# A change to a kernel

A Trainium2 kernel in raw Bass. Each change is traced through the code before it is run; then its result is given, and at the end why.

## The inputs

From the reference program:

~~~python
kernel_name = 'mk_macaron_d1_jaxref_r4_77d11f'
_drawn_inputs = setup_inputs
def setup_inputs(seed: int=0):
    np.random.seed(seed)
    _w = jnp.asarray
    def _L0_attn_setup():
        import jax, jax.numpy as jnp
        import numpy as np
        D_MODEL = 512
        N_HEAD = 16
        HEAD_DIM = D_MODEL // N_HEAD
        SCALE = 1.0 / HEAD_DIM ** 0.5
        key = jax.random.key(seed)
        kx, kq, kk, kv, ko = jax.random.split(key, 5)
        std = 1.0 / np.sqrt(D_MODEL)
        return {'x': jax.random.normal(kx, (2, 512, D_MODEL), dtype=jnp.float32), 'w_q': jax.random.normal(kq, (D_MODEL, D_MODEL), dtype=jnp.float32) * std, 'w_k': jax.random.normal(kk, (D_MODEL, D_MODEL), dtype=jnp.float32) * std, 'w_v': jax.random.normal(kv, (D_MODEL, D_MODEL), dtype=jnp.float32) * std, 'w_o': jax.random.normal(ko, (D_MODEL, D_MODEL), dtype=jnp.float32) * std}
    _L0_attn_in = _L0_attn_setup()
    def _L0_ffn_setup():
        import jax, jax.numpy as jnp
        import numpy as np
        @jax.custom_vjp
        def ste_sign(x):
            return jnp.sign(x)
        def _ste_fwd(x):
            return (jnp.sign(x), None)
        def _ste_bwd(_, g):
            return (g,)
        ste_sign.defvjp(_ste_fwd, _ste_bwd)
        D_MODEL = 512
        D_HIDDEN = 2048
        key = jax.random.key(seed)
        k_x, k_up, k_dn = jax.random.split(key, 3)
        x = jax.random.normal(k_x, (2, 512, D_MODEL), dtype=jnp.float32)
        up_weight = jax.random.normal(k_up, (D_HIDDEN, D_MODEL), dtype=jnp.float32) * 0.02
        down_weight = jax.random.normal(k_dn, (D_MODEL, D_HIDDEN), dtype=jnp.float32) * 0.02
        up_scale = jnp.ones((D_HIDDEN,), dtype=jnp.float32)
        down_scale = jnp.ones((D_MODEL,), dtype=jnp.float32)
        output_scale = jnp.ones((1,), dtype=jnp.float32)
        return {'x': x, 'up_weight': up_weight, 'down_weight': down_weight, 'up_scale': up_scale, 'down_scale': down_scale, 'output_scale': output_scale}
    _L0_ffn_in = _L0_ffn_setup()
    _d = {'L0_attn_x': _L0_attn_in['x'], 'L0_attn_w_q': _L0_attn_in['w_q'], 'L0_attn_w_k': _L0_attn_in['w_k'], 'L0_attn_w_v': _L0_attn_in['w_v'], 'L0_attn_w_o': _L0_attn_in['w_o'], 'L0_ffn_up_weight': _L0_ffn_in['up_weight'], 'L0_ffn_down_weight': _L0_ffn_in['down_weight'], 'L0_ffn_up_scale': _L0_ffn_in['up_scale'], 'L0_ffn_down_scale': _L0_ffn_in['down_scale'], 'L0_ffn_output_scale': _L0_ffn_in['output_scale']}
    _x0 = _d['L0_attn_x']
    _d['L0_attn_x'] = jax.random.normal(jax.random.fold_in(jax.random.key(seed), 1), (2, 2048, 512), dtype=_x0.dtype)
    del _x0
    return _d
def setup_inputs(seed=0):
    import zlib
    import numpy as np
    out = dict(_drawn_inputs(seed))
    spreads = {'L0_ffn_up_scale': (1.0, 0.2), 'L0_ffn_down_scale': (1.0, 0.2)}
    factors = {'L0_attn_w_q': 8.0, 'L0_attn_w_k': 8.0, 'L0_attn_w_v': 8.0, 'L0_attn_w_o': 8.0}
    for name, (base, spread) in spreads.items():
        noise = np.random.default_rng([zlib.crc32(name.encode()), seed]).standard_normal(out[name].shape)
        drawn = base * np.exp(spread * noise) if base else spread * noise
        out[name] = jnp.asarray(drawn.astype(out[name].dtype))
    for name, factor in factors.items():
        out[name] = (out[name] * factor).astype(out[name].dtype)
    return out
~~~

## The kernel

This version passes the check below. Parts that the changes do not touch are left out, as marked.

~~~python
import concourse.bass as bass
from concourse import mybir
from contextlib import ExitStack
F32 = mybir.dt.float32
F32R = mybir.dt.float32r
ALU = mybir.AluOpType
ACT = mybir.ActivationFunctionType
AX = mybir.AxisListType
P = 128
BATCH, SEQ, D, HID = 2, 2048, 512, 2048
TOK = BATCH * SEQ
HEADS, HD = 16, 32
SCALE = 1.0 / HD ** 0.5
EPS = 1e-5
CH = 512
NCH = TOK // CH
DT = D // P
# ... lines 18 to 20 left out
NH = BATCH * HEADS
# ... lines 22 to 25 left out
OUT_AT, HID_HI_AT, HID_LO_AT, INV_B_AT, X0_AT, RAW_AT = 80, 88, 96, 104, 112, 120
# ... lines 27 to 34 left out
def chunk(ap, n):
    return ap[:, :, n * CH:(n + 1) * CH]
class Chip:
# ... lines 38 to 40 left out
    def sb(self, name, at, shape, dt=F32):
        return self.nc.alloc_sbuf_tensor_at(name, shape, dt, offset=BASE + int(at * KIB))
    def sem(self, name):
        return self.ctx.enter_context(self.nc.semaphore(name))
NV, NA = 18, 4
# ... lines 46 to 48 left out
class Norm:
    def __init__(self, c, ones_mean):
# ... lines 51 to 55 left out
        self.cent, self.work = c.sb("norm_cent", CENT_AT, [P, DT, CH]), c.sb("norm_work", WORK_AT, [P, DT, CH])
# ... lines 57 to 59 left out
    def vector(self, dve, k, N, x, lo, hi):
        if k < 5:
            self.centre(dve, k, N, x)
        elif deferred(N):
            if k < 7:
                self.split_centred(dve, k - 5, N, lo, hi)
            elif k < 11:
                self.square_sums(dve, k - 7, N, k)
            else:
                self.invert(dve, k - 11, N, k, 2 if k == 15 else 0)
        elif k < 9:
            self.square_sums(dve, k - 5, N, k)
        elif k < 14:
            self.invert(dve, k - 9, N, k)
        else:
            self.scale_and_split(dve, k - 14, N, lo, hi)
    def centre(self, dve, k, N, x):
        nc, pair = self.nc, self.work[:, 0:2, :]
        if k < 4 and NV * N + k > 0:
            dve.wait_ge(self.dve, NV * N + k)
# ... lines 80 to 92 left out
    def split_centred(self, dve, i, N, lo, hi):
        h = HALF[i]
        dve.wait_ge(self.act, N * NA + 1 + i)
        self.nc.vector.tensor_tensor(lo[:, h, :], self.cent[:, h, :], f32(hi[:, h, :]), ALU.subtract).then_inc(self.dve, 1)
    def square_sums(self, dve, i, N, done):
# ... lines 98 to 101 left out
        else:
            dve.wait_ge(self.dve, NV * N + done)
# ... lines 104 to 110 left out
    def invert(self, dve, i, N, done, more=0):
        nc, inv, tmp = self.nc, self.inverse[N % 2], self.sum
        if i > 1:
            dve.wait_ge(self.dve, NV * N + done)
# ... lines 115 to 127 left out
    def scale_and_split(self, dve, i, N, lo, hi):
        nc, h = self.nc, HALF[i % 2]
        if i == 0:
            dve.wait_ge(self.dve, NV * N + 14)
# ... lines 132 to 134 left out
        else:
            dve.wait_ge(self.act, N * NA + i + 1)
            ins = nc.vector.tensor_tensor(lo[:, h, :], self.work[:, h, :], f32(hi[:, h, :]), ALU.subtract)
        ins.then_inc(self.dve, 1)
    def vector_first(self, dve, st):
        nc, x, work = self.nc, st.x[0], self.work
        for h, loaded in ((0, st.first_half), (1, st.loaded[0])):
            dve.wait_ge(loaded, 16)
# ... lines 143 to 151 left out
        for h in range(2):
            dve.wait_ge(self.act, 1 + h)
            ins = nc.vector.tensor_tensor(st.lo[0][:, HALF[h], :], self.cent[:, HALF[h], :], f32(st.hi[0][:, HALF[h], :]), ALU.subtract)
            ins.then_inc(self.dve, 2 - h)
    def vector_first_squares(self, dve):
# ... lines 157 to 164 left out
    def scalar_first(self, act, st):
        for h in range(2):
            act.wait_ge(self.first, 3 + h)
            self.nc.scalar.activation(st.hi[0][:, HALF[h], :], self.cent[:, HALF[h], :], ACT.Copy).then_inc(self.act, 1 + h)
# ... lines 169 to 171 left out
    def vector_high_and_square(self, dve, N, lo, hi):
        dve.wait_ge(self.dve, NV * N + 5)
        self.nc.vector.tensor_copy(hi, self.cent[:]).then_inc(self.act, 2)
        for i in range(2):
            self.split_centred(dve, i, N, lo, hi)
        self.nc.vector.tensor_tensor(self.work[:], self.cent[:], self.cent[:], ALU.mult).then_inc(self.act, 1)
    def scalar(self, act, k, N, hi):
        nc = self.nc
        if deferred(N):
            act.wait_ge(self.dve, N * NV + (12 if k == 3 else 5))
            step = (2, 3, 0, 1)[k]
            src = self.cent
        else:
            act.wait_ge(self.dve, N * NV + (5, 10, 15, 16)[k])
            step, src = k, self.work
        if step == 0:
            ins = nc.scalar.activation(self.work[:], self.cent[:], ACT.Square)
        elif step == 1:
            ins = nc.scalar.activation(self.sum[:], self.var[:], ACT.Sqrt)
        else:
            h = HALF[step - 2]
            ins = nc.scalar.activation(hi[:, h, :], src[:, h, :], ACT.Copy)
        ins.then_inc(self.act, 1)
    def tensor(self, pe, k, N):
        nc = self.nc
        pe.wait_ge(self.dve, N * NV + (4, 11 if deferred(N) else 9)[k])
        out = (self.mean_ps, self.var_ps)[k]
        nc.tensor.matmul(out[:], self.ones[:], self.sum_hi[:], start=True, stop=False)
        nc.tensor.matmul(out[:], self.ones[:], self.sum_lo[:], start=False, stop=True).then_inc(self.pe, 1)
# ... lines 201 to 214 stand in the diff
    def wait_loaded(self, eng, N):
        eng.wait_ge(self.loaded[N % 2], 16 * (N // 2 + 1))
# ... lines 217 to 223 stand in the diff
    def __init__(self, c, tag, up_raw, down_raw, order, stages, stage_of):
        self.order = order
        self.nc, self.up_raw, self.down_raw = c.nc, up_raw, down_raw
        self.up = c.sb(f"{tag}_up_w", BIG_AT, [P, 4, DT, CH], F32R)
        self.down = c.sb(f"{tag}_down_w", BIG_AT + 32, [P, HT, D], F32R)
        self.stages, self.stage_of = stages, stage_of
        self.loaded = [c.sem(f"{tag}_sign_loaded{i}") for i in range(len(stages))]
# ... lines 231 to 236 left out
    def wait_loaded(self, eng, q):
        eng.wait_ge(self.loaded[self.stage_of[q]], 16 * (len(self.before(q)) + 1))
    def load(self, sp, q):
        i = self.stage_of[q]
        if self.before(q):
            self.wait_made(sp, self.before(q)[-1])
        if q < 4:
            sp.dma_start(self.stages[i][:], self.up_raw[:, :, q * CH:(q + 1) * CH]).then_inc(self.loaded[i], 16)
        else:
            sp.dma_start(self.stages[i][:], self.down_raw[:, 4 * (q - 4):4 * (q - 3), :]).then_inc(self.loaded[i], 16)
# ... lines 247 to 264 left out
class HeadOut:
    def __init__(self, c, att, sums_scr, inv_all):
        self.nc, self.att, self.sums_scr, self.inv_all = c.nc, att, sums_scr, inv_all
        self.raw, self.total = c.sb("head_raw", HEAD_AT, [P, CH]), c.sb("head_total", HEAD_AT + 2, [P, CH])
        self.tot_t, self.inv_t = c.sb("head_tot_t", HEAD_AT + 4.75, [P, KT]), c.sb("head_inv_t", HEAD_AT + 4.8125, [P, KT])
# ... lines 270 to 305 left out
class OProj:
    def __init__(self, c, st, att, wo, inv_all):
        self.nc, self.st, self.att, self.wo, self.inv_all = c.nc, st, att, wo, inv_all
        self.raw = c.sb("op_raw", RAW_AT, [P, DT, CH])
        early = (c.sb("op_inv_first", LO0_AT, [P, DT, CH]), c.sb("op_inv_second", OUT_AT, [P, DT, CH]))
        inv_b = c.sb("op_inv_b", INV_B_AT, [P, DT, CH])
        self.inv = [early[0], early[1]] + [inv_b] * (NCH - 2)
        self.loaded, self.scaled = c.sem("op_loaded"), c.sem("op_scaled")
        self.hi_done, self.lo_done = c.sem("op_hi_done"), c.sem("op_lo_done")
        self.ready, self.added = c.sem("op_ready"), c.sem("op_added")
    def bank(self, t):
        return (self.st.norm.mean_ps, self.st.norm.var_ps)[t % 2]
    def load(self, sp, m):
        if m > 0:
            sp.wait_ge(self.lo_done, m)
        sp.dma_start(self.raw[:], chunk(self.att, m)).then_inc(self.loaded, 16)
        per = P // HD
        for i in range(per):
            src = self.inv_all[i::per, m * CH:(m + 1) * CH]
            sp.dma_start(self.inv[m][i * HD:(i + 1) * HD, :, :],
                         src.unsqueeze(0).to_broadcast([HD, DT, CH])).then_inc(self.loaded, 16)
    def pool_scale(self, pool, m):
        pool.wait_ge(self.loaded, OP_LOADS * (m + 1))
        self.nc.gpsimd.tensor_tensor(flat(self.raw[:]), flat(self.raw[:]), flat(self.inv[m][:]), ALU.mult).then_inc(self.scaled, 1)
    def pool_split_lo(self, pool, m):
        pool.wait_ge(self.hi_done, m + 1)
        self.nc.gpsimd.tensor_tensor(flat(self.st.lo[m % 2][:]), flat(self.raw[:]), flat(f32(self.st.hi[m % 2][:])),
                                     ALU.subtract).then_inc(self.lo_done, 1)
    def scale(self, dve, m):
        dve.wait_ge(self.loaded, OP_LOADS * (m + 1))
        self.nc.vector.tensor_tensor(self.raw[:], self.raw[:], self.inv[m][:], ALU.mult).then_inc(self.scaled, 1)
    def split_hi(self, act, m):
        act.wait_ge(self.scaled, m + 1)
        self.nc.scalar.activation(self.st.hi[m % 2][:], self.raw[:], ACT.Copy).then_inc(self.hi_done, 1)
    def split_lo(self, dve, m):
        dve.wait_ge(self.hi_done, m + 1)
        self.nc.vector.tensor_tensor(self.st.lo[m % 2][:], self.raw[:], f32(self.st.hi[m % 2][:]),
                                     ALU.subtract).then_inc(self.lo_done, 1)
    def product(self, pe, m, t, steps=range(STEPS)):
        parts = (self.st.hi[m % 2], self.st.lo[m % 2])
# ... lines 346 to 360 left out
class Ffn:
    def __init__(self, c, tag, N0, st, signs, x_out, vecs, oproj=None):
        self.nc, self.N0, self.st, self.signs, self.x_out, self.vecs, self.oproj = c.nc, N0, st, signs, x_out, vecs, oproj
        self.hid_hi = c.sb(f"{tag}_hid_hi", HID_HI_AT, [P, RING, CH], F32R)
        self.hid_lo = c.sb(f"{tag}_hid_lo", HID_LO_AT, [P, RING, CH], F32R)
        self.hid = c.sb(f"{tag}_hid", HID_AT, [P, RAW, CH])
# ... lines 367 to 370 left out
        self.scaled, self.out_done = c.sem(f"{tag}_scaled"), c.sem(f"{tag}_out_done")
        self.last_ready, self.last_out = c.sem(f"{tag}_last_ready"), c.sem(f"{tag}_last_out")
    def steps(self, n):
        if self.oproj is None and n == NCH - 1:
# ... lines 375 to 385 stand in the diff
        if n == NCH - 2:
            return ({6: (0, 1, 2, 3), 8: (4,), 9: (5, 6, 7, 8), 10: (9,), 11: (10,), 12: (11, 12, 13), 13: (14, 15), 15: (16, 17)},
                    {8: (0,), 11: (1,), 13: (2, 3)}, {8: 0, 11: 1}, 2)
# ... lines 389 to 392 left out
    def store(self, sp, n):
        sp.dma_start(chunk(self.x_out, n), self.st.out[:]).then_inc(self.st.stored, 16)
    def in_pieces(self, n):
        return self.oproj is not None and n == NCH - 1
    def store_pieces(self, sp, n):
        for dt in range(DT):
            sp.wait_ge(self.last_out, dt + 1)
            sp.dma_start(chunk(self.x_out, n)[:, dt, :], self.st.out[:, dt, :]).then_inc(self.st.stored, 16)
    def vector(self, dve, n, late={}, last_step=None):
        nc, st, N, oproj = self.nc, self.st, self.N0 + n, self.oproj
        dve_at, _, _, add_at = self.steps(n)
        for ht in range(HT):
# ... lines 405 to 409 left out
            if ht in late:
                late[ht](dve)
            if oproj and n + 2 < NCH and ht == 7:
                oproj.scale(dve, n + 2)
            if self.ahead(n):
# ... lines 415 to 420 left out
                for k in dve_at.get(ht, ()):
                    st.vector_norm(dve, k, N + 1)
# ... lines 423 to 428 left out
        if N % NCH or self.oproj:
            dve.wait_ge(st.stored, 16 * (n + (NCH if self.oproj else 0)))
        x, down = st.x[N % 2], self.vecs["down"]
        if deferred(N):
            dve.wait_ge(st.norm.dve, NV * N + NV)
            for dt in range(DT):
                nc.vector.scalar_tensor_tensor(st.out[:, dt, :], self.down_ps[dt][:], down[:, dt:dt + 1],
                                               st.norm.inverse[N % 2][:], ALU.mult, ALU.mult).then_inc(self.scaled, 1)
            dve.wait_ge(self.scaled, DT * (n + 1))
# ... lines 438 to 446 left out
    def scalar(self, act, n, make_at=None, late={}):
        nc, st, N, oproj = self.nc, self.st, self.N0 + n, self.oproj
        act_at = self.steps(n)[1]
        for ht in range(HT):
            act.wait_ge(self.up_ready, n * HT + ht + 1)
            if n * HT + ht >= RAW:
                act.wait_ge(self.hid_ready, n * HT + ht + 1 - RAW)
            nc.scalar.activation(self.hid[:, ht % RAW, :], self.up_ps[ht % 2][:], ACT.Relu, scale=self.vecs["up"][:, ht:ht + 1])
            if n * HT + ht >= RING:
                act.wait_ge(self.hid_used, n * HT + ht + 1 - RING)
            nc.scalar.activation(self.hid_hi[:, ht % RING, :], self.up_ps[ht % 2][:], ACT.Relu,
                                 scale=self.vecs["up"][:, ht:ht + 1]).then_inc(self.up_read, 1)
            for step in late.get(ht, ()):
                step(act)
            if make_at and ht in make_at:
                self.signs.make(act, make_at[ht])
            if self.ahead(n):
                for k in act_at.get(ht, ()):
# ... lines 465 to 471 stand in the diff
            if ht < HT:
                if n * HT + ht >= 2:
                    pe.wait_ge(self.up_read, n * HT + ht - 1)
                if n == 0 and ht % 4 == 0:
                    signs.wait_made(pe, ht // 4)
                for dt in range(DT):
                    if ht == 0 and dt % 2 == 0:
                        st.wait_half(pe, N, dt // 2)
                    for i, part in enumerate((st.hi, st.lo)):
                        ins = nc.tensor.matmul(self.up_ps[ht % 2][:], signs.up[:, ht // 4, dt, ht % 4 * P:(ht % 4 + 1) * P],
                                               part[N % 2][:, dt, :], start=(dt == 0 and i == 0),
                                               stop=(dt == DT - 1 and i == 1))
# ... lines 484 to 490 stand in the diff
            h = ht - LAG
            if h >= 0:
                if h == 0 and n > 0:
                    pe.wait_ge(self.scaled, DT * n)
                if h == 0 and free:
                    free(pe)
                if n == 0 and h % 4 == 0:
                    signs.wait_made(pe, 4 + h // 4)
                pe.wait_ge(self.hid_ready, n * HT + h + 1)
                for dt in range(DT):
                    for i, part in enumerate((self.hid_hi, self.hid_lo)):
                        ins = nc.tensor.matmul(self.down_ps[dt][:], signs.down[:, h, dt * P:(dt + 1) * P],
                                               part[:, h % RING, :], start=(h == 0 and i == 0),
                                               stop=(h == HT - 1 and i == 1))
                    if h == HT - 1 and self.in_pieces(n):
                        ins.then_inc(self.last_ready, 1)
                if h < HT - 1 or not self.in_pieces(n):
                    ins.then_inc(self.hid_used, 1)
            if ht in pe_at and oproj and self.ahead(n):
                st.norm.tensor(pe, pe_at[ht], N + 1)
NT, QR = 12, 4
# ... lines 512 to 515 left out
class Qkv:
    def __init__(self, c, st, w_st, qk_parts, v_scr):
        self.nc, self.st, self.w_st, self.qk_parts, self.v_scr, self.N0 = c.nc, st, w_st, qk_parts, v_scr, NCH
        self.w_hi, self.w_lo = c.sb("qkv_w_hi", BIG_AT, [P, 3, DT, D], F32R), c.sb("qkv_w_lo", BIG_AT + 24, [P, 3, DT, D], F32R)
        self.o_hi, self.o_lo = c.sb("qkv_o_hi", BIG_AT + 48, [P, QR, CH], F32R), c.sb("qkv_o_lo", BIG_AT + 56, [P, QR, CH], F32R)
        self.o_v = c.sb("qkv_o_v", RAW_AT, [P, QR, CH])
        self.out_ps = c.bank[4:8]
        self.w_loaded, self.w_rounded, self.w_split = c.sem("qkv_w_loaded"), c.sem("qkv_w_rounded"), c.sem("qkv_w_split")
# ... lines 524 to 531 stand in the diff
            sp.dma_start(self.w_st[w][:], raw[w]).then_inc(self.w_loaded, 16)
    def all_stored(self, eng, n):
        for s in range(QR):
            eng.wait_ge(self.stored[s], PER_O * n)
    def store(self, sp, n, t):
        s = t % QR
        if t < 8:
            sp.wait_ge(self.qk_read, 8 * n + t + 1)
            rows = slice((t % 4) * P, (t % 4 + 1) * P)
            for part, src in ((0, self.o_hi), (1, self.o_lo)):
                dst = self.qk_parts[t // 4][part][rows, n * CH:(n + 1) * CH]
                sp.dma_start(dst, f32(src[:, s, :])).then_inc(self.stored[s], 16)
        else:
            sp.wait_ge(self.v_read, 4 * n + t - 8 + 1)
            row = n * CH + (t - 8) * P
            sp.dma_start(self.v_scr[row:row + P, :], self.o_v[:, s, :]).then_inc(self.stored[s], 16)
    def slot_free(self, eng, n, t):
        if PER_O * n + BEFORE[t // 4] > 0:
            eng.wait_ge(self.stored[t % QR], PER_O * n + BEFORE[t // 4])
# ... lines 551 to 559 left out
    def vector(self, dve, n, t):
        s = t % QR
        if t < 8:
            dve.wait_ge(self.act_read, n * 8 + t + 1)
            self.nc.vector.tensor_tensor(self.o_lo[:, s, :], self.out_ps[s][:], f32(self.o_hi[:, s, :]),
                                         ALU.subtract).then_inc(self.qk_read, 1)
        if n < NCH - 1:
            for k in self.DVE_AT.get(t, ()):
                self.st.vector_norm(dve, k, self.N0 + n + 1)
    def scalar(self, act, n, t):
        s = t % QR
        act.wait_ge(self.out_ready, n * NT + t + 1)
        self.slot_free(act, n, t)
        if t < 8:
            self.nc.scalar.activation(self.o_hi[:, s, :], self.out_ps[s][:], ACT.Copy).then_inc(self.act_read, 1)
        else:
            self.nc.scalar.activation(self.o_v[:, s, :], self.out_ps[s][:], ACT.Copy).then_inc(self.v_read, 1)
        if n < NCH - 1:
            for k in self.ACT_AT.get(t, ()):
                self.st.scalar_norm(act, k, self.N0 + n + 1)
    def tensor(self, pe, n, t, between=None):
        st, N = self.st, self.N0 + n
        w, parts = (self.w_hi, self.w_lo), (st.hi[N % 2], st.lo[N % 2])
        which, i = t // 4, t % 4
        if n == 0 and (which == 0 or i == 0):
            pe.wait_ge(self.w_split, i + 1 if which == 0 else DT + which)
        if t >= QR:
            pe.wait_ge(self.qk_read, 8 * n + t - QR + 1)
        elif n > 0:
            pe.wait_ge(self.v_read, 4 * (n - 1) + t + 1)
        for dt in range(DT):
            if t == 0 and dt % 2 == 0:
                st.wait_half(pe, N, dt // 2)
            for a, b in PARTS3:
                if which < 2:
                    left, right = w[a][:, which, dt, i * P:(i + 1) * P], parts[b][:, dt, :]
                else:
                    left, right = parts[b][:, dt, i * P:(i + 1) * P], w[a][:, which, dt, :]
                ins = self.nc.tensor.matmul(self.out_ps[t % QR][:], left, right,
                                            start=(dt == 0 and (a, b) == (0, 0)),
                                            stop=(dt == DT - 1 and (a, b) == (1, 0)))
            if dt == 1 and between:
                between(pe)
        ins.then_inc(self.out_ready, 1)
        if n < NCH - 1 and t in self.PE_AT:
            st.norm.tensor(pe, self.PE_AT[t], N + 1)
# ... lines 606 to 645 left out
class Attention:
    def __init__(self, c, qk_parts, v_scr, head_out, ident, ones_sum):
        self.nc, self.qk_parts, self.v_scr, self.head_out, self.ident, self.ones_sum = c.nc, qk_parts, v_scr, head_out, ident, ones_sum
        self.q_st = [c.sb(f"att_q{i}", at, [P, SEQ], F32R) for i, at in enumerate((OUT_AT, HID_LO_AT, X0_AT))]
        self.k_st = [c.sb(f"att_k{i}", at, [P, SEQ], F32R) for i, at in enumerate((HID_HI_AT, INV_B_AT, RAW_AT))]
        self.v_st = [c.sb(f"att_v{i}", at, [P, KT, HD]) for i, at in enumerate((HID_AT + 2, HID_AT, INV_AT))]
        self.prob = [c.sb(f"att_p{i}", BIG_AT + 8 * i, [P, SEQ]) for i in range(PR)]
        self.acc = [c.sb(f"att_acc{i}", at, [P, SEQ]) for i, at in enumerate((CENT_AT, HI1_AT))]
        self.dma_acc = [[c.sb(f"att_dma_acc{i}_{x}", at, [P, SEQ]) for x, at in enumerate(ats)]
                        for i, ats in enumerate(((WORK_AT, SUM_AT), (LO1_AT, X1_AT)))]
        self.row_max = [c.sb(f"att_row_max{i}", HEAD_AT + 4 + 0.25 * i, [P, KT, QC]) for i in range(2)]
        self.neg_max = c.sb("att_neg_max", HEAD_AT + 4.5, [P, KT])
        self.neg_hi, self.neg_lo = c.sb("att_neg_hi", HEAD_AT + 5, [KT, P], F32R), c.sb("att_neg_lo", HEAD_AT + 5.5, [KT, P], F32R)
        self.m_ps, self.s_ps, self.o_ps = c.bank[0:4], c.bank[4:7], c.bank[7]
        self.loaded = [c.sem(f"att_loaded{i}") for i in range(NB)]
        self.ones_set = c.sem("att_ones_set")
# ... lines 662 to 671 left out
    def load(self, sp, X):
        b, row, col = X % NB, X % HEADS * HD, X // HEADS * SEQ
        for which, st in ((0, self.q_st[b]), (1, self.k_st[b])):
            for i, part in enumerate(((0, 0, 1), (0, 1, 0))[which]):
                sp.dma_start(f32(st[i * HD:(i + 1) * HD, :]),
                             self.qk_parts[which][part][row:row + HD, col:col + SEQ]).then_inc(self.loaded[b], 16)
        sp.dma_start(self.v_st[b][:], self.v_scr[col:col + SEQ, row:row + HD].rearrange("(t p) d -> p t d", p=P)
                     ).then_inc(self.loaded[b], 16)
# ... lines 680 to 687 left out
    def set_ones(self, b):
        self.nc.gpsimd.memset(f32(self.k_st[b][KQ:KM, :]), 1.0).then_inc(self.ones_set, 1)
# ... lines 690 to 714 left out
    def join_chains(self, pool, H):
# ... lines 716 to 719 left out
        first, second = self.dma_acc[H % 2]
        pool.sem_inc(self.move_begun, 1)
        self.nc.gpsimd.dma_start(first[:], second[:], accum_op=ALU.add).then_inc(self.chains_joined, 16)
# ... lines 723 to 793 left out
    def first_maxima(self, pe, n):
        T = n // UNITS
        if n % UNITS == 0:
            pe.wait_ge(self.loaded[T], PER)
# ... lines 798 to 823 left out
    def sums(self, pe, H):
        out, first, last = self.sums_bank(H), not direct(H), not chains_joined(H)
        pe.wait_ge(self.summed, all_adds(H))
        for q in range(QC):
            rows = slice(q * HD, (q + 1) * HD)
            self.nc.tensor.matmul(out[rows, :], self.ones_sum[:], self.acc[H % 2][:, q * CH:(q + 1) * CH], start=first, stop=False)
        for x in range(CHAINS if last else 1):
            if last:
                pe.wait_ge(self.dma_summed[x], 16 * all_moves(H, x))
            else:
                pe.wait_ge(self.chains_joined, 16 * (H + 1))
            for q in range(QC):
                rows = slice(q * HD, (q + 1) * HD)
                ins = self.nc.tensor.matmul(out[rows, :], self.ones_sum[:], self.dma_acc[H % 2][x][:, q * CH:(q + 1) * CH],
                                            start=False, stop=(x == CHAINS - 1 or not last))
        ins.then_inc(self.t_ready, 1)
# ... lines 840 to 851 left out
    def tensor_group(self, pe, H, u, beside=None):
# ... lines 853 to 855 left out
        for kt in range(G * u, G * u + G):
            T = H + 1 + (kt + LEAD) // KT
            if kt == KT - LEAD and T < NH:
                pe.wait_ge(self.loaded[T % NB], PER * (T // NB + 1))
# ... lines 860 to 871 left out
            if kt >= 0:
                self.out_tile(pe, H, kt)
            elif H > 0:
                self.out_tile(pe, H - 1, KT + kt)
# ... lines 876 to 888 stand in the diff
    with ctx:
        def const(n, shape, dt=F32):
            return ctx.enter_context(nc.sbuf_tensor(n, shape, dt))
        def dram(n, shape, dt=F32):
            return nc.dram_tensor(n, shape, dt, kind="Internal").ap()
        x1 = dram("x_after_ffn", [P, DT, TOK])
        qk_parts = [[dram(f"{n}_{part}", [D, TOK]) for part in ("hi", "lo")] for n in ("q", "k")]
# ... lines 896 to 905 left out
        st = Stream(c, ones_mean)
        norm = st.norm
        w_st = [c.sb(f"qkv_raw{w}", at, [P, DT, D]) for w, at in enumerate((WO_AT, WO_AT + 8, RAW_AT))]
        order1, order2 = (0, 4, 1, 5, 2, 6, 3, 7), (0, 1, 4, 5, 2, 6, 3, 7)
        signs1 = Signs(c, "ffn1", upT, downT, order1, w_st, {0: 0, 4: 1, 1: 2, 5: 0, 2: 1, 6: 2, 3: 0, 7: 1})
        ffn1 = Ffn(c, "ffn1", 0, st, signs1, x1, vecs)
        qkv = Qkv(c, st, w_st, qk_parts, v_scr)
        wo = [c.sb(f"wo_{part}", WO_AT + 8 * i, [P, DT, D], F32R) for i, part in enumerate(("hi", "lo"))]
        wo_raw = c.sb("wo_raw", HI0_AT, [P, DT, D])
        wo_loaded, wo_done = c.sem("wo_loaded"), c.sem("wo_done")
        head_out = HeadOut(c, att_scr, sums_scr, inv_all)
        att = Attention(c, qk_parts, v_scr, head_out, ident, ones_sum)
        oproj = OProj(c, st, att_scr.rearrange("(t p) n -> p t n", p=P), wo, inv_all)
        stage2 = (c.sb("sign_stage", HID_HI_AT, [P, DT, CH]), st.out, norm.cent, norm.work)
        signs2 = Signs(c, "ffn2", upT, downT, order2, stage2, {0: 0, 4: 0, 1: 1, 5: 1, 3: 1, 7: 1, 2: 2, 6: 3})
        ffn2 = Ffn(c, "ffn2", 2 * NCH, st, signs2, outT, vecs, oproj)
        LAST = NH - 1
        MAKE1 = {0: 4, 1: 1, 3: 5, 5: 2, 7: 6, 9: 3, 11: 7}
        MAKE2 = {2: 5, 4: 2, 5: 6, 7: 3, 10: 7}
        with nc.Block() as block:
            @block.sync
            def _(sp):
                st.load_first(sp, xT)
                signs1.load(sp, order1[0])
# ... lines 930 to 932 left out
                for q in order1[1:4]:
                    signs1.load(sp, q)
                st.load(sp, 1, xT)
                for q in order1[4:]:
                    signs1.load(sp, q)
                for q in order1[-3:]:
                    signs1.wait_made(sp, q)
                qkv.load_weights(sp, (w_qT, w_kT, w_vT))
                for n in range(NCH):
# ... lines 942 to 950 stand in the diff
                    if n < NCH - 2:
                        sp.wait_ge(norm.dve, NV * (NCH + n + 1))
                        st.load(sp, NCH + n + 2, x1)
                    for t in range(NT):
                        qkv.store(sp, n, t)
                        if n == 4 and t == 2:
                            qkv.all_stored(sp, 4)
                            sp.wait_ge(att.ones_set, 2)
                            att.load(sp, 0)
                        if n == 4 and t == 6:
                            att.load(sp, 1)
                        if (n, t) == FIRST_TURN:
                            att.max_rows(sp, 0)
                qkv.all_stored(sp, NCH)
                for H in range(NH):
                    if H > 0:
                        att.head_free(sp, H)
                    if H + 2 < NH:
                        att.load(sp, H + 2)
                    if H == 0:
                        sp.dma_start(wo_raw[:], w_oT).then_inc(wo_loaded, 16)
                    if H == LAST - 1:
                        oproj.load(sp, 0)
                        st.load(sp, 2 * NCH, x1)
                    if H == LAST:
                        signs2.load(sp, 0)
                        oproj.load(sp, 1)
                    if H > 0:
                        head_out.store_out(sp, H - 1)
                    if H == LAST:
                        sp.wait_ge(oproj.scaled, 2)
                        signs2.load(sp, 1)
                    if H > 0:
                        head_out.move_sums(sp, H - 1)
                    if H < LAST:
# ... lines 986 to 988 left out
                signs2.load(sp, 4)
                sp.wait_ge(att.t_ready, NH)
                st.load(sp, 2 * NCH + 1, x1)
                signs2.load(sp, 5)
                head_out.store_out(sp, LAST)
                sp.wait_ge(norm.dve, NV * 2 * NCH + 9)
                signs2.load(sp, 2)
                signs2.load(sp, 6)
                head_out.move_sums(sp, LAST)
                oproj.load(sp, 2)
                signs2.load(sp, 3)
                head_out.store_inverse(sp, LAST)
                signs2.load(sp, 7)
                sp.wait_ge(head_out.out_stored, 16 * QC * NH)
                sp.wait_ge(head_out.inv_stored, 16 * NH)
                for n in range(NCH):
                    if 1 <= n < NCH - 2:
                        oproj.load(sp, n + 2)
                    if ffn2.in_pieces(n):
                        ffn2.store_pieces(sp, n)
                        continue
                    sp.wait_ge(ffn2.out_done, n + 1)
                    if n < NCH - 2:
                        st.load(sp, 2 * NCH + n + 2, x1)
                    ffn2.store(sp, n)
                sp.wait_ge(st.stored, 16 * (2 * NCH + DT - 1))
            @block.gpsimd
            def _(pool):
                nc.gpsimd.memset(f32(ones_mean[:]), 1.0 / D)
                nc.gpsimd.memset(ones_sum[:], 1.0)
                nc.gpsimd.memset(ident[:], 0.0).then_inc(const_set, 1)
                pool.wait_ge(const_set, 1)
# ... lines 1021 to 1028 stand in the diff
                for H in range(NH):
                    for kt in range(KT):
                        if 0 < H < LAST and kt == 0:
                            att.join_chains(pool, H - 1)
# ... lines 1033 to 1036 left out
                        if H == LAST - 1 and kt == 7:
                            oproj.pool_scale(pool, 0)
                        if H == LAST - 1 and kt == 9:
                            oproj.pool_split_lo(pool, 0)
                        if H == LAST and kt == 5:
# ... lines 1042 to 1045 left out
            def _(dve):
                norm.vector_first(dve, st)
# ... lines 1048 to 1050 left out
                def norm_steps(N, *steps):
                    def run(e):
                        for k in steps:
                            st.vector_norm(e, k, N)
                    return run
# ... lines 1056 to 1068 stand in the diff
                    for t in range(NT):
                        for b in range(FIRST_AT.get((n, t), 0)):
                            att.first_block(dve, FIRST_FROM[n, t] + b)
                        qkv.vector(dve, n, t)
                        if n == 0 and t in LATE_SPLIT:
                            qkv.split_lo_weights(dve, LATE_SPLIT[t])
                        if (n, t) == (FIRST_TURN[0], FIRST_TURN[1] - 1):
                            att.negate(dve, 0)
                        if (n, t) == FIRST_TURN:
                            att.rows_out(dve, 0, att.m_ps[2])
                for H in range(NH):
                    for kt in range(KT):
                        att.vector_tile(dve, H, kt)
                        if H == LAST - 1 and kt == 15:
                            st.wait_loaded(dve, 2 * NCH)
                            oproj.add(dve, 0, 0)
                        if H == LAST and kt in (1, 3, 5):
                            oproj.add(dve, 0, (kt + 1) // 2)
                        if H == LAST and kt == 6:
                            dve.wait_ge(oproj.added, DT)
                            dve.wait_ge(att.t_ready, LAST)
                            for k in range(5):
                                st.vector_norm(dve, k, 2 * NCH)
                            norm.vector_high_and_square(dve, 2 * NCH, st.lo[0][:], st.hi[0][:])
                            for k in range(7, 12):
                                st.vector_norm(dve, k, 2 * NCH)
# ... lines 1095 to 1098 left out
                def then_late(e):
                    head_out.invert(e, LAST)
                for n in range(NCH):
                    late = {1: first_late, 4: norm_steps(2 * NCH, 12), 5: norm_steps(2 * NCH, 13, 14, 15), 6: then_late}
                    ffn2.vector(dve, n, late if n == 0 else {})
            @block.scalar
            def _(act):
                signs1.make(act, 0)
                norm.scalar_first(act, st)
                act.wait_ge(const_loaded, 48)
# ... lines 1109 to 1115 stand in the diff
                act.wait_ge(ffn1.hid_used, NCH * HT)
                for i in (DT, DT + 1):
                    qkv.round_weights(act, i)
                for n in range(NCH):
                    for t in range(NT):
                        qkv.scalar(act, n, t)
                for H in range(NH):
                    for kt in range(KT):
                        att.scalar_tile(act, H, kt)
                        if H == 1 and kt == 8:
                            act.wait_ge(qkv.w_split, len(W_PARTS))
                            act.wait_ge(wo_loaded, 16)
                            nc.scalar.activation(flat(wo[0][:]), flat(wo_raw[:]), ACT.Copy).then_inc(wo_done, 1)
                        if H == LAST - 1 and kt == 10:
# ... lines 1130 to 1134 left out
                head_out.copy_out(act, LAST, att.o_ps)
                signs2.wait_made(act, 4)
                def sums_late(e):
                    e.wait_ge(att.t_ready, NH)
                    head_out.copy_sums(e, LAST, att.sums_bank(LAST))
                def split_late(e):
                    oproj.split_hi(e, 1)
# ... lines 1142 to 1148 stand in the diff
            def _(pe):
                pe.wait_ge(const_set, 2)
                norm.tensor(pe, 0, 0)
                for n in range(NCH):
                    ffn1.tensor(pe, n)
# ... lines 1154 to 1161 stand in the diff
                                att.first_maxima(e, first + b)
                        qkv.tensor(pe, n, t, between)
                        for b in range(count // 2, count):
                            att.first_maxima(pe, first + b)
                        if (n, t) == FIRST_TURN:
                            att.transpose_max(pe, 0, att.m_ps[2])
                pe.wait_ge(qkv.qk_read, 8 * NCH)
                pe.wait_ge(qkv.v_read, 4 * NCH)
                for H in range(NH):
                    for u in range(NG):
                        def beside(i):
                            t = u + 1 if H == LAST else 0
                            first = (H, u, i) == (LAST - 1, NG - 1, 0)
# ... lines 1175 to 1177 left out
                            if (H, u, i) == (LAST, 0, 0):
                                pe.wait_ge(att.neg_dve, NEG * NH)
                            if (H, u) == (LAST - 1, NG - 1) or (H == LAST and u < 3):
                                oproj.product(pe, 0, t, range(STEPS * i // 8, STEPS * (i + 1) // 8))
                            if (H, u, i) == (LAST, 4, 3):
                                norm.tensor(pe, 0, 2 * NCH)
                            if (H, u, i) == (LAST, 7, 3):
                                norm.tensor(pe, 1, 2 * NCH)
# ... lines 1186 to 1199 stand in the diff
    from concourse import bacc
    from concourse.bass_utils import run_bass_kernel_spmd
    def tiles(a):
# ... lines 1203 to 1224 left out
~~~

## The check

Each version is built for the chip and then run in the instruction-level simulator with its race detector on. The run must end, and the outputs must be finite and agree with the reference within bounds. A version can fail by a data race, a semaphore race, a deadlock, NaN or inf, wrong values, a read of memory that it has not written, or a refusal by the build. The simulator fills memory that was never written with NaN and refuses most reads of bytes that still belong to an earlier tile.

## Change 1, to the kernel above

~~~diff
--- before.py
+++ after.py
@@ -201,14 +201,17 @@
 class Stream:
     def __init__(self, c, ones_mean):
         self.x = [c.sb(f"x{i}", at, [P, DT, CH]) for i, at in enumerate((X0_AT, X1_AT))]
+        self.second = c.sb("x_second_of_attention", INV_B_AT, [P, DT, CH])
         self.out = c.sb("x_out", OUT_AT, [P, DT, CH])
         self.hi = [c.sb(f"hi{i}", at, [P, DT, CH], F32R) for i, at in enumerate((HI0_AT, HI1_AT))]
         self.lo = [c.sb(f"lo{i}", at, [P, DT, CH], F32R) for i, at in enumerate((LO0_AT, LO1_AT))]
         self.norm = Norm(c, ones_mean)
         self.loaded = [c.sem(f"x_loaded{i}") for i in range(2)]
         self.stored, self.first_half = c.sem("x_stored"), c.sem("x_first_half")
+    def input(self, N):
+        return self.second if N == NCH + 1 else self.x[N % 2]
     def load(self, sp, N, src):
-        sp.dma_start(self.x[N % 2][:], chunk(src, N % NCH)).then_inc(self.loaded[N % 2], 16)
+        sp.dma_start(self.input(N)[:], chunk(src, N % NCH)).then_inc(self.loaded[N % 2], 16)
     def load_first(self, sp, src):
         for h, sem in ((0, self.first_half), (1, self.loaded[0])):
             sp.dma_start(self.x[0][:, HALF[h], :], chunk(src, 0)[:, HALF[h], :]).then_inc(sem, 16)
@@ -217,7 +220,7 @@
     def wait_half(self, pe, N, h):
         pe.wait_ge(self.norm.dve, NV * N + (6 if deferred(N) else NV - 1) + h)
     def vector_norm(self, dve, k, N):
-        self.norm.vector(dve, k, N, self.x[N % 2][:], self.lo[N % 2][:], self.hi[N % 2][:])
+        self.norm.vector(dve, k, N, self.input(N)[:], self.lo[N % 2][:], self.hi[N % 2][:])
     def scalar_norm(self, act, k, N):
         self.norm.scalar(act, k, N, self.hi[N % 2][:])
 class Signs:
@@ -375,11 +378,11 @@
             return ({3: (0, 1), 4: (2, 3), 6: (4,), 8: (5, 6), 9: (7, 8), 11: (9,), 12: (10,), 13: (11, 12), 14: (13, 14, 15), 15: (16, 17)},
                     {6: (0,), 11: (1,), 14: (2, 3)}, {6: 0, 11: 1}, 2)
         if self.oproj is None and n == 0:
-            return ({5: (0, 1), 6: (2, 3), 8: (4,), 9: (5, 6), 11: (7, 8), 12: (9, 10), 13: (11,), 14: (12,), 15: (13, 14, 15)},
-                    {8: (0, 1), 10: (2,), 13: (3,)}, {8: 0, 13: 1}, 4)
+            return ({6: (0, 1), 7: (2, 3), 9: (4,), 10: (5, 6), 12: (7, 8), 13: (9, 10), 14: (11,), 15: (12, 13, 14, 15)},
+                    {9: (0, 1), 11: (2,), 14: (3,)}, {9: 0, 14: 1}, 4)
         if self.oproj is None:
-            return ({3: (0, 1), 4: (2, 3), 6: (4,), 8: (5, 6), 10: (7, 8), 11: (9, 10), 12: (11,), 13: (12,), 14: (13, 14, 15)},
-                    {6: (0, 1), 8: (2,), 12: (3,)}, {6: 0, 12: 1}, 2)
+            return ({3: (0, 1), 4: (2, 3), 6: (4,), 8: (5, 6), 10: (7, 8), 11: (9, 10), 13: (11,), 14: (12,), 15: (13, 14, 15)},
+                    {6: (0, 1), 8: (2,), 13: (3,)}, {6: 0, 13: 1}, 2)
         if n == 0:
             return ({8: (0, 1, 2, 3), 10: (4,), 11: (5, 6), 12: (7, 8, 9, 10), 14: (11,), 15: (12, 13, 14, 15)},
                     {10: (0, 1), 11: (2,), 14: (3,)}, {10: 0, 13: 1}, 4)
@@ -465,7 +468,7 @@
                     st.scalar_norm(act, k, N + 1)
         if oproj and n + 2 < NCH:
             oproj.split_hi(act, n + 2)
-    def tensor(self, pe, n, free=None):
+    def tensor(self, pe, n, free=None, early=None):
         nc, st, N, oproj, signs = self.nc, self.st, self.N0 + n, self.oproj, self.signs
         _, _, pe_at, add_at = self.steps(n)
         for ht in range(HT + LAG):
@@ -484,7 +487,9 @@
                 ins.then_inc(self.up_ready, 1)
             if oproj and add_at <= ht < add_at + DT and self.ahead(n):
                 oproj.product(pe, n + 1, ht - add_at)
-            if (n, ht) == (0, 1) and not oproj:
+            if ht == 1 and early:
+                early(pe)
+            if (n, ht) == (0, 2) and not oproj:
                 st.norm.tensor(pe, 1, N)
             if ht in pe_at and not oproj and self.ahead(n):
                 st.norm.tensor(pe, pe_at[ht], N + 1)
@@ -524,8 +529,8 @@
         self.out_ready, self.act_read = c.sem("qkv_out_ready"), c.sem("qkv_act_read")
         self.qk_read, self.v_read = c.sem("qkv_qk_read"), c.sem("qkv_v_read")
         self.stored = [c.sem(f"qkv_stored{i}") for i in range(QR)]
-    DVE_AT = {-1: (0, 1, 2, 3), 1: (4,), 2: (5, 6, 7, 8), 5: (9,), 6: (10, 11, 12, 13, 14, 15), 8: (16, 17)}
-    ACT_AT = {1: (0,), 5: (1,), 7: (2, 3)}
+    DVE_AT = {-1: (0, 1, 2, 3), 1: (4,), 2: (5, 6), 3: (7, 8), 5: (9,), 6: (10,), 7: (11, 12, 13), 8: (14, 15), 10: (16, 17)}
+    ACT_AT = {1: (0,), 5: (1,), 9: (2, 3)}
     PE_AT = {1: 0, 5: 1}
     def load_weights(self, sp, raw):
         for w in range(3):
@@ -876,13 +881,13 @@
         if u == sums_after(H) and H > 0:
             self.bank_free(pe, H, SUMS_SLOT)
             self.sums(pe, H - 1)
-FIRST_AT = {**{(4, t): 2 for t in range(8, NT)}, **{(n, t): 1 if t % 3 else 2 for n in (5, 6) for t in range(NT)},
-            **{(7, t): 4 for t in (0, 1, 2, 3, 4, 5, 8, 9, 10, 11)}}
+FIRST_AT = {**{(4, t): 2 for t in range(8, NT)}, **{(n, t): 2 if t in (4, 11) else 1 for n in (5, 6) for t in range(NT)},
+            **{(7, t): 4 for t in range(7)}, (7, 9): 5, (7, 10): 5, (7, 11): 6}
 FIRST_FROM = {}
 for _n in range(4, NCH):
     for _t in range(NT):
         FIRST_FROM[_n, _t] = sum(k for at, k in FIRST_AT.items() if at < (_n, _t))
-FIRST_TURN = (NCH - 1, 6)
+FIRST_TURN = (NCH - 1, 7)
 FOUR_FROM = FIRST_FROM[NCH - 1, 0]
 def macaron_kernel(nc, xT, w_qT, w_kT, w_vT, w_oT, upT, downT, up_scale, down_scale, output_scale, outT):
     ctx = ExitStack()
@@ -942,9 +947,10 @@
                     sp.wait_ge(ffn1.out_done, n + 1)
                     if n < NCH - 2:
                         st.load(sp, n + 2, xT)
-                    else:
-                        sp.wait_ge(st.stored, 16 * (n - NCH + 3))
-                        st.load(sp, n + 2, x1)
+                    if n == NCH - 2:
+                        sp.wait_ge(st.stored, 16 * 2)
+                        st.load(sp, NCH, x1)
+                        st.load(sp, NCH + 1, x1)
                     ffn1.store(sp, n)
                 sp.wait_ge(st.stored, 16 * NCH)
                 for n in range(NCH):
@@ -1021,8 +1027,9 @@
                 nc.gpsimd.affine_select(out=ident[:], in_=ident[:], compare_op=ALU.not_equal, fill=1.0,
                                         base=0, pattern=[[-1, P]], channel_multiplier=1).then_inc(const_set, 1)
                 pool.wait_ge(ffn1.hid_used, NCH * HT)
-                for b in (0, 1):
-                    att.set_ones(b)
+                att.set_ones(0)
+                pool.wait_ge(norm.dve, NV * (NCH + 1) + 5)
+                att.set_ones(1)
                 qkv.all_stored(pool, NCH)
                 att.set_ones(2)
                 pool.wait_ge(att.ones_set, NB)
@@ -1056,13 +1063,16 @@
                 def first_weights(e):
                     qkv.split_lo_weights(e, 0)
                     qkv.split_lo_weights(e, 1)
+                    st.wait_loaded(e, NCH + 1)
+                    for k in qkv.DVE_AT[-1]:
+                        st.vector_norm(e, k, NCH + 1)
                 for n in range(NCH):
-                    late = {0: norm.vector_first_squares, 2: norm_steps(0, 11), 3: norm_steps(0, 12), 4: norm_steps(0, 13, 14, 15)}
+                    late = {0: norm.vector_first_squares, 3: norm_steps(0, 11), 4: norm_steps(0, 12), 5: norm_steps(0, 13, 14, 15)}
                     ffn1.vector(dve, n, late if n == 0 else {}, first_weights if n == NCH - 1 else None)
                 for i in range(2, DT):
                     qkv.split_lo_weights(dve, i)
                 for n in range(NCH):
-                    if n < NCH - 1:
+                    if 0 < n < NCH - 1:
                         st.wait_loaded(dve, NCH + n + 1)
                         for k in qkv.DVE_AT[-1]:
                             st.vector_norm(dve, k, NCH + n + 1)
@@ -1109,7 +1119,7 @@
                 def first_root(e):
                     st.scalar_norm(e, 3, 0)
                 for n in range(NCH):
-                    ffn1.scalar(act, n, MAKE1 if n == 0 else None, {2: (first_root,)} if n == 0 else {})
+                    ffn1.scalar(act, n, MAKE1 if n == 0 else None, {3: (first_root,)} if n == 0 else {})
                 act.wait_ge(ffn1.up_ready, NCH * HT)
                 for i in range(DT):
                     qkv.round_weights(act, i)
@@ -1142,7 +1152,7 @@
                 def tiles_late(e):
                     for x in range(CHAINS):
                         e.wait_ge(att.dma_summed[x], 16 * all_moves(LAST, x))
-                late_act = {0: (sums_late,), 1: (split_late, tiles_late)}
+                late_act = {1: (sums_late, split_late, tiles_late)}
                 for n in range(NCH):
                     ffn2.scalar(act, n, MAKE2 if n == 0 else None, late_act if n == 0 else {})
             @block.tensor
@@ -1154,8 +1164,8 @@
                 pe.wait_ge(ffn1.up_read, NCH * HT)
                 for n in range(NCH):
                     for t in range(NT):
-                        if n == 0 and t == 1:
-                            pe.wait_ge(ffn1.scaled, DT * NCH)
+                        if n == 0 and 1 <= t <= 3:
+                            pe.wait_ge(ffn1.scaled, DT * (NCH - 1) + (t if t < 3 else DT))
                         first, count = FIRST_FROM.get((n, t), 0), FIRST_AT.get((n, t), 0)
                         def between(e):
                             for b in range(count // 2):
@@ -1186,14 +1196,15 @@
                         att.tensor_group(pe, H, u, beside)
                 for kt in range(KT - G, KT):
                     att.out_tile(pe, LAST, kt)
-                att.sums(pe, LAST)
+                def last_sums(e):
+                    att.sums(e, LAST)
                 def banks_read(e):
                     e.wait_ge(head_out.out_copied, NH)
                     e.wait_ge(head_out.sums_copied, NH)
                 pe.wait_ge(att.exp_done, UNITS * NH)
                 pe.wait_ge(head_out.sums_copied, LAST)
                 for n in range(NCH):
-                    ffn2.tensor(pe, n, banks_read if n == 0 else None)
+                    ffn2.tensor(pe, n, *((banks_read, last_sums) if n == 0 else ()))
 def kernel(L0_attn_x, L0_attn_w_q, L0_attn_w_k, L0_attn_w_v, L0_attn_w_o, L0_ffn_up_weight, L0_ffn_down_weight,
            L0_ffn_up_scale, L0_ffn_down_scale, L0_ffn_output_scale):
     import numpy as np
~~~

### Trace

1. Hunks in order.
- `Stream`: new buffer `second` at `INV_B_AT`, 4·512·4 B = 8 KiB at offset 104. `input(N)` picks it for N = 9; `load` and `vector_norm` use it.
- `Ffn.steps`: later norm slots for ffn1, n = 0 and the middle n.
- `Ffn.tensor`: new `early` hook at ht == 1; the variance product of N = 0 moves from ht 1 to ht 2.
- `Qkv.DVE_AT/ACT_AT`: steps spread out, ending at t = 10 and t = 9.
- `FIRST_AT`, `FIRST_TURN`: new block counts; the turn moves from t = 6 to t = 7.
- sync: loads 8 and 9 both issue at n = 6.
- gpsimd: `set_ones(1)` waits on `norm.dve`.
- vector: norm 9 steps 0..3 move into `first_weights`; `late` shifts by one.
- scalar: `first_root` moves to ht 3, `sums_late` to ht 1.
- tensor: the single `scaled` wait becomes three; the last sums move into ffn2.

2. Who else holds 104..112? The printed tenants are `att_k1` and `op_inv_b`. `hid_lo` starts at 96, and `att_q1`, 8 KiB at that same offset, lives beside `att_k1`, so the slots are 8 KiB apart. The norm and hid regions are reused by attention buffers that live beside `att_k1`. `att_k1` is first written by `set_ones(1)`, then by `att.load(sp, 1)` at n = 4.

The reads of `second` are norm 9 steps k < 5 (`self.centre(dve, k, N, x)`); later steps use cent and work. Five increments give 9·18+5 = 167, which is exactly the new pool wait. `sp.wait_ge(att.ones_set, 2)` then orders the DMA. This reuse is closed.

3. Does load 9 share `loaded[1]` with a load still in flight? Loads 1, 3, 5, 7, 9 count 16 to 80, and norm 9 waits 16·(4+1) = 80. Load 9 issues after `out_done` 7. Norm 7 runs ahead in ffn1 n = 6, before that `out_done`; its wait line is left out, but norm 7 must have consumed load 7. The source, x1 chunk 1, needs `stored` ≥ 32, which is waited. `out` serializes stores through `dve.wait_ge(st.stored, 16 * n)`, so 32 can only mean chunks 0 and 1. Load 8 into x[0] follows chunk 6's residual read through `out_done` 7.

Later loads: N = 10 waits `norm.dve` 162, N = 11 waits 180, and x[1]'s chunk 7 residual ended at `out_done` 8.

4. Norm 9 steps 0..3 inside `first_weights`. k = 0 waits `norm.dve` 162, all of norm 8. At n = 7, `dve_at` ends `15: (16, 17)`. The call of `last_step` is in left-out lines, which at the earliest follow the printed `dve_at` loop. Could k = 0 overwrite `work` while ScalarE reads it? Norm 8 steps 16 and 17 wait act counts 3 and 4, the two reads of `work`. `x[1]` is still needed by chunk 7's residual, which is why `second` exists. `inverse[1]` is not written before step 9. In qkv, `0 < n` skips these steps once, so none runs twice.

5. ffn1 n = 0, norm 0: VectorE `late[0]` reaches 11; PE variance at ht 2; k = 11 at DVE ht 3; root at act ht 3 waits 12; k = 12 at DVE ht 4; 13..15 at ht 5, reaching 18 because k = 15 adds `more=2`. Norm 1 k = 0 at ht 6 waits 18. PE ht 2 needs only `up_read` 1, so there is no cycle.

Norm 1: mean at PE ht 9 (k = 3 at DVE 7), k = 4 at DVE 9, hi copies at act 9, k = 5, 6 at 10, square at act 11, k = 7 at 12, k = 10 at 13, PE variance at 14 waits 11, k = 11 at 14, root at act 14, k = 12 at 15. PE ht 14 needs `up_read` 13, from act ht 12, before act blocks. Middle n: k = 10 at 11, PE 13, k = 11 at 13, root at act 13, k = 12 at 14. The order holds.

6. qkv slots: k = 4 at t 1, square at act 1, k = 7, 8 at t 3, variance at PE 5 waits 9, k = 9 at t 5, root at act 5 waits 10, k = 10 at t 6, k = 14, 15 at t 8, copies at act 9 wait 15 and 16, k = 16, 17 at t 10. PE t = 11 needs `qk_read` 8n+8, given at DVE t = 7, before DVE can wait on act 9. The next chunk's `wait_half` values, 17 and 18, arrive at t 10. No cycle.

7. Block counts. Old: 8 + 16 + 16 + 40 = 80. New: 8 + 14 + 14 + (28 + 5 + 5 + 6) = 80. Before (7,7): 8 + 28 + 28 = 64, as before the old turn; `negate` at DVE (7,6) follows blocks 60..63. `FOUR_FROM` goes 40 to 36, still a multiple of four. Blocks resume at t 9, with two empty turns for `m_ps[2]`. A group of six over four banks needs VectorE to drain as PE goes; VectorE's six `first_block` calls sit in the same t, ahead of anything that needs later PE work. The bank waits inside these helpers are left out.

8. `scaled` waits: 29 at t 1, 30 at t 2, 32 at t 3. The deferred branch increments once per dt in order. Are out banks 5, 6, 7 the banks of `down_ps[0..2]`? The assignment is left out. Passing code let t = 0 write bank 4 after `up_read` alone, so bank 4 was not a down bank. The waits fit down banks starting at 5 but do not prove it.

9. Last sums at ffn2 PE ht 1. Who needs `t_ready` = 32 before PE gets there? Sync waits for it before load 17, after issuing sign loads 0, 1 and 4. PE ht 0 and 1 need `wait_made` 0 and norm 16 halves, both earlier. Act ht 1 gets `up_ready` 2 before PE's sums. No cycle.

What do the sums read? `acc[1]` at HI1, `dma_acc[1]` at LO1 and X1. `split_hi` of m = 1 writes HI1: it now follows `sums_late`, which waits `t_ready` 32. `lo[1]` follows `hi_done`; x[1]'s load follows `t_ready`. PSUM: old ffn2 up products ran beside the unread last sums, so the up banks are disjoint. `free` still waits `sums_copied` NH before down; at ht 1 `early` precedes the down block.

10. No fault found on printed lines. The riskiest access is the PE write of bank 5 at t = 1 after `scaled` 29, resting on an unseen bank map; the riskiest new buffer, `second`, is closed by `pool.wait_ge(norm.dve, NV * (NCH + 1) + 5)`. The forecast is a pass, with a race on down banks as the remaining risk.

Verdict before the run: it passes the check (chance of passing: 82 in 100).

### Result

The version passed the check. It also gave the right result on a Trainium2 chip.

## Why change 1 passed

A near version failed with a data race:

~~~text
RaceCondition: Single-core race (core 0)
WRITE(att_k1_89) without proper synchronization with prior op WRITE(x_second_of_attention_51) that updates x_loaded1 to 80, but this WRITE only waited on x_loaded1 >= 64. The prior op is SDMA packets on HWDGE queue of SP (qSPDynamicHW) engines 0,1,2,3,4,5,6,7,8,9,10,11,12,13,14,15 (#30 on engine 0).
Prior Instruction I-172 :  SP DMACopy out=[dt.float32@x_second_of_attention_51_set:[[2048, 128], [512, 4], [1, 512]]] in=[dt.float32@x_after_ffn_set+512:[[4096, 512], [1, 1], [1, 512]]] queue=qSPDynamicHW mode=Copy oob_is_err=True cce_op=AluOpType.bypass single_packet=False ant_dge_precooked=False  update:S[x_loaded1]+=16
[cut]
~~~

From that version to this one:

~~~diff
--- before.py
+++ after.py
@@ -1028,6 +1028,7 @@
                                         base=0, pattern=[[-1, P]], channel_multiplier=1).then_inc(const_set, 1)
                 pool.wait_ge(ffn1.hid_used, NCH * HT)
-                for b in (0, 1):
-                    att.set_ones(b)
+                att.set_ones(0)
+                pool.wait_ge(norm.dve, NV * (NCH + 1) + 5)
+                att.set_ones(1)
                 qkv.all_stored(pool, NCH)
                 att.set_ones(2)
~~~

`second` and `att_k1` both start at `INV_B_AT`. Load 9 now lands there while `set_ones(1)` puts 1.0 into part of the same bytes, so an early memset would collide with the load or destroy input that norm 9 has not read yet. In the kernel before the change, load 9 went to `x[1]`, so waiting for `ffn1.hid_used` was enough.

`pool.wait_ge(norm.dve, NV * (NCH + 1) + 5)` keeps it right. It waits for 18·9 + 5 = 167, the value after steps 0 to 4 of norm 9. By the code's branch `if k < 5`, these are the only steps handed `x`. Before step 0 VectorE waits `st.wait_loaded(e, NCH + 1)`, which is 16·(4 + 1) = 80, so 167 implies both that the DMA landed and that its data was read. VectorE reaches step 4 in qkv chunk 0 at t = 1 without needing Pool there, and the sync engine waits `ones_set` 2 before `att.load(sp, 0)`.

The near version lacks only that line; its loop makes the same two `set_ones` calls. Its message names the load raising `x_loaded1` to 80 and an `att_k1` write that knew only 64, the count of load 7; likely this is the memset. The deciding rule, in the message, is that the write must be synchronized with the load before it.

The trace in hindsight. The forecast was right. Step 2 decided it: it found the shared offset, computed 167 and tied it to the last reader of `second`. Step 3's counts, 16 to 80, agree with the message's 64 and 80. Step 8 rested on an unseen bank map for `down_ps`, step 7 on bank waits inside left-out helpers, step 5 on the left-out body of `vector_first_squares`, and step 4 on the left-out call of `last_step`. The pass settles the doubt about banks 5 to 7 for the simulator's check. Step 10 ranked that bank doubt first, while the near version shows the `INV_B_AT` reuse to be a line the change truly depends on; step 10 named its closing line as well.

To carry over. When a new load buffer is placed at the offset of a later phase's buffer, find the earliest write to that later buffer, a memset included, and check that it waits for the last read of the loaded data.
